# A change to a kernel

A Trainium2 kernel in raw Bass. Each change is traced through the code before it is run; then its result is given, and at the end why.

## The inputs

From the reference program:

~~~python
kernel_name = 'mk_gnn_preln_d2_gnn_r16_14cde9'
~~~

The reference program's inputs, by name, type and shape:

~~~text
x: float32 [3125, 256]
src: int32 [103125]
dst: int32 [103125]
edge_type_16: int32 [103125]
L0_gnn_W1: float32 [256, 256]
L0_gnn_b1: float32 [256]
L0_gnn_W2: float32 [256, 256]
L0_gnn_b2: float32 [256]
L0_gnn_W3: float32 [256, 256]
L0_gnn_b3: float32 [256]
L1_gnn_relvectors: float32 [16, 256]
L1_gnn_w_ih: float32 [768, 256]
L1_gnn_w_hh: float32 [768, 256]
L1_gnn_b_ih: float32 [768]
L1_gnn_b_hh: float32 [768]
~~~

## The kernel

This version passes the check below. Parts that the changes do not touch are left out, as marked.

~~~python
from contextlib import ExitStack
import concourse.bass as bass
from concourse import mybir
ALU = mybir.AluOpType
ACT = mybir.ActivationFunctionType
AX_X = mybir.AxisListType.X
F32, F16, I32 = mybir.dt.float32, mybir.dt.float16, mybir.dt.int32
RMAX = bass.bass_isa.ReduceOp.max
P = 128
EPS = 1e-5
BANK = 512
QUARTERS = 4
SUPER = QUARTERS * P
WINDOW = 20
# ... lines 15 to 17 left out
REL_ROW = 96
PACK, PACK_BITS = 5, 6
STEP_LEAST, STEP_MOST = 2, 5
OFFSET_LOADS, WORDS_AT = (11, 8, 7, 7, 8), (2, 4, 6, 8)
# ... lines 22 to 24 left out
GROUP = 4
REL_STAGES = 4
EARLY = 21
# ... lines 28 to 31 left out
LOADS = 4
BLOCK = 32
class Count:
    def __init__(self, sem, by=1):
        self.sem, self.by, self.n = sem, by, 0
    def up(self):
        self.n += self.by
        return self.sem, self.by
# ... lines 40 to 46 stand in the diff
    T = -(-N // P)
    TAIL = N - (T - 1) * P
    NS = -(-E // SUPER)
    Q = -(-NS // P)
    FULL = E // SUPER
# ... lines 52 to 55 left out
    CW = (N + WINDOW) // 2 * 2
    HALVES = D // P
    G = 3 * D
    CHUNK = BANK
    NC = -(-N // CHUNK)
# ... lines 61 to 66 left out
    SP, PE, DVE, ACTE, POOL = nc.sync, nc.tensor, nc.vector, nc.scalar, nc.gpsimd
    def rows(t):
        return P if t < T - 1 else TAIL
    with ExitStack() as ctx:
        def sb(name, shape, dt):
            return ctx.enter_context(nc.sbuf_tensor(name, shape, dt))
        def sem(name):
            return ctx.enter_context(nc.semaphore(name))
        count = sb("count", [P, T, CW], F16)
        node_a = sb("node_a", [P, T, 2, D], F16)
        node_b = sb("node_b", [P, T, 2, D], F16)
        params = sb("params", [P, (2 * HALVES + 3) * D], F32)
        weight = [params[:, i * HALVES * D:(i + 1) * HALVES * D].rearrange("p (f d) -> p f d", f=HALVES) for i in range(2)]
        bias = [params[:, (2 * HALVES + i) * D:(2 * HALVES + i + 1) * D] for i in range(3)]
# ... lines 81 to 87 stand in the diff
        stats = sb("stats", [P, 2, 6], F32)
        moments = sb("moments", [P, T, 2], F32)
        rstd = sb("rstd", [P, T], F32)
# ... lines 91 to 95 left out
        bounds = sb("bounds", [P, 8], F32)
        scales = sb("scales", [P, 8], F32)
# ... lines 98 to 100 left out
        ps = ctx.enter_context(nc.psum_tensor("ps", [P, 8, BANK], F32))
# ... lines 102 to 131 left out
        def aside(t, n, first=0):
# ... lines 133 to 146 left out
        w_early = [aside(i, 2 * HALVES * D).bitcast(F32).rearrange("p (f d) -> p f d", f=HALVES) for i in range(2)]
# ... lines 148 to 157 left out
        def piece(of, n, dt=F16):
# ... lines 159 to 187 left out
        NEAR, FAR = 3, 4
        PAIRED = T // 2
# ... lines 190 to 214 left out
        AHEAD = len(x1_tile)
        NH_BANK, H_BANK, RZ_BANK, NI_BANK = 2, 3, (4, 5), 6
# ... lines 217 to 225 left out
        w_in = [sem(f"w{i}_in") for i in range(3)]
# ... lines 227 to 231 left out
        dve_seq, act_seq = Count(sem("dve_seq")), Count(sem("act_seq"))
# ... lines 233 to 543 left out
        STATE_LOADS = P // BLOCK
# ... lines 545 to 688 left out
        (win_done, win_written, counts_done, hist_due, degrees_done, factors_ready,
# ... lines 690 to 696 stand in the diff
        x_turned, x_turned_out, x_weighted, tail_cleared = (sem(n) for n in ("x_turned", "x_turned_out", "x_weighted", "tail_cleared"))
        x_centred = [sem(f"x_centred{i}") for i in range(2)]
        ranks_counted, counts_out, columns_read = sem("ranks_counted"), sem("counts_out"), sem("columns_read")
# ... lines 700 to 706 stand in the diff
            "sums_done", "sums_out", "conv_done", "conv_read", "node_scaled", "node_high", "node_ready"))
        pair_mixed, pair_high, pair_ready, far_stored = (sem(n) for n in ("pair_mixed", "pair_high", "pair_ready", "far_stored"))
        far_in = [sem(f"far_in{c}") for c in range(FAR)]
# ... lines 710 to 715 stand in the diff
        x_again = [sem(f"x_again{k}") for k in range(XS)]
        x1_out = [sem(f"x1_out{k}") for k in range(XS)]
        chunks = [0, NC - 1, *range(1, NC - 1)]
        tiles_of = {c: list(range(c * CHUNK // P, min((c + 1) * CHUNK // P, T))) for c in range(NC)}
        order = [t for c in chunks for t in tiles_of[c]]
        place = {t: i for i, t in enumerate(order)}
        done_before = [sum(len(tiles_of[c]) for c in chunks[:i]) for i in range(NC + 1)]
# ... lines 723 to 729 left out
        LATER_TURNS = 8
# ... lines 731 to 773 left out
        def early_dram(first, end):
            size = P * 2 * D
            return flat_dram[first * size:end * size].rearrange("(t p d) -> p t d", p=P, d=2 * D)
# ... lines 777 to 831 left out
        def beside_pe(beat):
# ... lines 833 to 859 left out
            t = beat - WEIGH_AT
# ... lines 861 to 867 stand in the diff
                    PE.wait_ge(table_ready, t - 2)
                for f in range(HALVES):
                    last = PE.matmul(weighed(t)[0:m, :], turned_x(t)[:, f, 0:m], w_early[0][:, f, :], start=(f == 0), stop=(f == HALVES - 1))
# ... lines 871 to 900 left out
        def loops(op, first=0, end=T, engine=DVE):
# ... lines 902 to 1005 left out
        def scale_dve(step):
            TOP = 16.0
            one = 1 << 23
            if step == 0:
# ... lines 1010 to 1013 left out
                DVE.tensor_scalar(bounds[:, 2:3], fours[:, 4:5], TOP, 4.0, ALU.max, ALU.mult).then_inc(*dve_seq.up())
            elif step == 1:
                DVE.wait_ge(*dve_seq.now)
                DVE.scalar_tensor_tensor(out=bounds[:, 1:2], in0=fours[:, 1:2], scalar=bounds[:, 0:1], in1=fours[:, 3:4],
# ... lines 1018 to 1024 stand in the diff
                                  ALU.bitwise_and).then_inc(*dve_seq.up())
            elif step == 4:
# ... lines 1027 to 1088 left out
        def beside_act(beat):
            if beat == 6:
                ACTE.wait_ge(small_in, 48)
# ... lines 1092 to 1098 stand in the diff
                m = rows(t)
                ACTE.wait_ge(x_summed, min(t // 6, XG) + 1)
                ACTE.activation(h1[0:m, t, :], h1[0:m, t, :], ACT.Identity, bias=moments[0:m, t, 0:1], scale=2.0).then_inc(x_centred[0], 1)
# ... lines 1102 to 1114 left out
            if 0 <= t < T:
# ... lines 1116 to 1119 left out
                if t == T - 1:
                    ACTE.activation(node_a[:, t, :, :].rearrange("p a d -> p (a d)").rearrange("p (k c) -> p k c", c=P),
                                    ident16[:, :].unsqueeze(1).to_broadcast([P, 2 * HALVES, P]), ACT.Copy, scale=0.0).then_inc(tail_cleared, 1)
# ... lines 1123 to 1130 stand in the diff
            SP.dma_start(xt[1][:, :], spread(convs[0][1])).then_inc(bias1_in, 16)
            def store(u):
                SP.wait_ge(node_ready, u + 1)
                SP.dma_start(early_dram(u, u + 1)[:, 0, :], staged[u % 2].rearrange("p a d -> p (a d)")).then_inc(early_stored[u % 2], 16)
# ... lines 1135 to 1147 left out
            for g, (first, end) in enumerate(RELOADS):
                for u in range(stored, end):
                    store(u)
# ... lines 1151 to 1162 stand in the diff
            SP.wait_ge(conv_done, T)
            for c in range(CHAPTERS):
# ... lines 1165 to 1171 left out
                first = min(n, FULL - g0 * GROUP)
                SP.dma_start(chapter_starts[:, c % 2, 0:first], dst[g0 * GROUP * SUPER:(g0 * GROUP + first) * SUPER].rearrange("(p s e) -> p s e", p=1, e=SUPER)[:, :, 0],
# ... lines 1174 to 1180 stand in the diff
            return h % AGG_RING, max(h - AGG_RING + 1, 0)
        LOW_ROWS = [(TAIL, slice(0, REL_ROW - TAIL)), (REL_ROW + R, slice(REL_ROW - TAIL, TAIL))]
        DOUBLED = REL_ROW + R + TAIL - (REL_ROW - TAIL)
# ... lines 1184 to 1187 left out
        def sums_pe(h, nodes, c, f, tail_rows, sources, first, last, ready_at, between):
            cols = min(CHUNK, N - c * CHUNK)
            b, read = sums_bank(h)
            if first and read:
                PE.wait_ge(sums_out, read)
            for n, t in enumerate(sources):
                k = P if t < T - 1 else tail_rows
                if ready_at is not None:
                    PE.wait_ge(*ready_at(t))
                parts = range(1 if k == DOUBLED else 2)
                if k == DOUBLED and ready_at is not None:
                    PE.wait_ge(tail_doubled, 32)
                    PE.wait_ge(low_moved, 32)
                    PE.wait_ge(rel_rows_free, 1)
                for part in parts:
                    done = PE.matmul(ps[:, b, 0:cols], nodes[0:k, t, part, f * P:(f + 1) * P],
                                     count[0:k, t, c * CHUNK:c * CHUNK + cols],
                                     start=(first and n == 0 and part == 0), stop=(last and t == sources[-1] and part == parts[-1]))
                if last and t == sources[-1]:
                    done.then_inc(sums_done, 1)
                between(n)
        def with_tail(h, tail_rows, sources):
            return [T - 1, *sources] if h % 2 and tail_rows != REL_ROW + R else [*sources, T - 1]
        LATE = tiles_of[chunks[-1]]
        SOON = [t for t in order if t != T - 1 and t not in LATE]
        def first_sums_pe(h0, nodes, tail_rows, ready_at, between):
            for f in range(HALVES):
                sums_pe(h0 + f, nodes, chunks[0], f, tail_rows, SOON, True, False, ready_at, nothing if f else between)
            for f in range(HALVES):
                sums_pe(h0 + f, nodes, chunks[0], f, tail_rows, with_tail(h0 + f, tail_rows, LATE), False, True, ready_at, nothing)
        def conv_pe(j, i, t, at_col, sums):
# ... lines 1219 to 1229 stand in the diff
            PE.wait_ge(win_written, NS)
            PE.wait_ge(chunk_looped, 1)
            for u in range(EARLY, T):
                m = rows(u)
                PE.wait_ge(conv_read, u - OUT_SLOTS + 1)
                for t in range(T):
# ... lines 1236 to 1259 stand in the diff
                paired_sums_pe(p, paired_sums_next_pe)
            for n in range(gru_before(2), T):
                gru_pe(n)
        def convs_pe(layer, h0, i):
            c = chunks[i]
# ... lines 1265 to 1271 stand in the diff
                      tuple(block_sums_b)]
# ... lines 1273 to 1275 left out
        def columns_of(p, half):
            return slice(p * FREED + half * CHUNK, p * FREED + (half + 1) * CHUNK)
        def block(p, half, odd):
            return count[:, odd:T - 1:2, columns_of(p, half)]
        T1, B11, B21, B22, T2, T3, T4 = range(NEAR + FAR)
        OF_BLOCK = {T1: (1, 0), B11: (0, 0), B21: (0, 1), B22: (0, 1), T2: (1, 0), T3: (1, 0), T4: (1, 1)}
# ... lines 1282 to 1295 stand in the diff
            if which in (T2, T3):
# ... lines 1297 to 1331 left out
        def last_tail_pe(p):
            PE.wait_ge(*block_out_at(p, "t3"))
            tail_pe(p, T3, 1, 1).then_inc(last_done, 1)
        def paired_sums_first_pe(p):
# ... lines 1336 to 1342 stand in the diff
            product_pe(p, B11, early, True, next_of_first)
            product_pe(p, T1, early, True, nothing)
            product_pe(p, B21, early, True, nothing)
            PE.wait_ge(far_in[T4 - NEAR], 16)
# ... lines 1347 to 1370 left out
        def paired_sums_next_pe(p):
# ... lines 1372 to 1388 left out
            PE.wait_ge(*block_out_at(p, "t1"))
            PE.wait_ge(*step_at(p, "s4"))
            product_pe(p, B22, every, False, nothing)
# ... lines 1392 to 1398 stand in the diff
            gru_pe(n + 5)
            PE.wait_ge(*block_out_at(p, "t2"))
            PE.wait_ge(*step_at(p, "s3"))
            product_pe(p, T3, every, False, nothing).then_inc(product_done, 1)
# ... lines 1403 to 1430 left out
        def block_dve(p, which):
            blocks_of = block_sums[p % 2]
            to, of, plus, after = {"t1": (BLOCK_22, T1, first_sum, T1), "c11": (BLOCK_11, B21, first_sum, B21),
                                   "t2": (BLOCK_12, T2, first_sum, T2), "c12": (BLOCK_12, B22, blocks_of[BLOCK_12], B22),
# ... lines 1435 to 1441 stand in the diff
                                     op0=ALU.mult, op1=ALU.add).then_inc(block_out, 1)
        def node_factor_dve(i):
            DVE.tensor_scalar(dscale[:, :], dinv[:, :], scales[:, i:i + 1], None, ALU.mult).then_inc(*dve_seq.up())
            DVE.wait_ge(*dve_seq.now)
        def relu_tiles_dve(layer, tiles, first, nodes_next):
            for n, t in enumerate([*tiles, None]):
                if n:
                    before, j = tiles[n - 1], first + n - 1
                    mb, kb = rows(before), before % 2
                if t is not None:
                    m, k = rows(t), t % 2
                    DVE.wait_ge(conv_done, first + n + 1)
                    if first + n >= 2:
                        DVE.wait_ge(node_scaled, first + n - 1)
                    DVE.scalar_tensor_tensor(out=work[k][0:m, :], in0=ps[0:m, 4 + (first + n) % 4, 0:D], scalar=dinv[0:m, t:t + 1],
                                             in1=bias[layer][0:m, :], op0=ALU.mult, op1=ALU.add).then_inc(conv_read, 1)
                if n:
                    DVE.wait_ge(node_high, j + 1)
                    DVE.tensor_tensor(nodes_next[0:mb, before, 1, :], scaled[kb][0:mb, :], nodes_next[0:mb, before, 0, :],
                                      ALU.subtract).then_inc(node_ready, 1)
                if t is not None:
                    DVE.wait_ge(conv_read, first + n + 1)
                    if first + n >= 2:
                        DVE.wait_ge(node_ready, first + n - 1)
                    DVE.tensor_scalar(scaled[k][0:m, :], work[k][0:m, :], 0.0, dscale[0:m, t:t + 1],
                                      ALU.max, ALU.mult).then_inc(node_scaled, 1)
        def layers_dve():
# ... lines 1469 to 1475 left out
# ... lines 1476 to 1489 stand in the diff
                norm_dve(i, c)
            last = tiles_of[chunks[-1]]
# ... lines 1492 to 1507 left out
            for p in range(1, 3):
# ... lines 1509 to 1524 left out
                block_dve(p, "c22")
                gru_tile_dve(gru_order, gru_before(p) - 1)
# ... lines 1527 to 1533 stand in the diff
                first_sums_dve(c // 2)
# ... lines 1535 to 1545 left out
        def pair_mix_dve(i):
# ... lines 1547 to 1550 left out
            DVE.tensor_tensor(pair[:, 4, :], pair[:, 3, :], pair[:, 0, :], ALU.subtract).then_inc(*dve_seq.up())
            DVE.wait_ge(*dve_seq.now)
# ... lines 1553 to 1561 stand in the diff
        def norm_dve(nth, c):
            tiles = tiles_of[c]
            cols = slice(tiles[0], tiles[-1] + 1)
            for t in tiles:
                n = place[t]
                m, k, j, slot = rows(t), t % 2, 2 * T + n, n % XS
# ... lines 1568 to 1603 left out
        def node_high_act(j, t, nodes_next):
            m, k = rows(t), t % 2
            ACTE.wait_ge(node_scaled, j + 1)
            ACTE.activation(nodes_next[0:m, t, 0, :], scaled[k][0:m, :], ACT.Copy).then_inc(node_high, 1)
        def sums_act(h, to, cols, inverse_scale):
            ACTE.wait_ge(sums_done, h + 1)
            ACTE.activation(to[:, 0:cols], ps[:, sums_bank(h)[0], 0:cols], ACT.Copy, scale=inverse_scale).then_inc(sums_out, 1)
# ... lines 1611 to 1630 stand in the diff
                sums_act(h0 + HALVES * i, agg[:, 0, :], cols, scales[:, 4:5])
# ... lines 1632 to 1657 left out
        def norm_act(c, between):
# ... lines 1659 to 1672 left out
            for i in of:
                if i >= 2:
                    ACTE.wait_ge(pair_ready, 2 * (i - 1))
                    ACTE.wait_ge(state_turned, place[2 * i - 3] + 1 if i > PAIRS_BEFORE_TAIL + 1 else place[T - 1] + 1)
                    ACTE.wait_ge(node_ready, 2 * T + 1)
                for t in (2 * i, 2 * i + 1):
                    ACTE.activation(shaped_tile(t), x_tile[place[t] % XS][:, :].rearrange("p (f d) -> p f d", f=HALVES), ACT.Relu, bias=newt[:, 1, t:t + 1],
# ... lines 1680 to 1700 stand in the diff
                t, slot = order[n], n % XS
                if n >= XS:
                    SP.wait_ge(x1_shaped, n - XS + 1)
                    SP.wait_ge(x1_out[slot], 16 * (n // XS))
                SP.dma_start(x_tile[slot][0:rows(t), :], x[t * P:t * P + rows(t), :]).then_inc(x_again[slot], 16)
            for n in range(XS):
# ... lines 1707 to 1713 stand in the diff
                                     mixed_dram.rearrange("i p (c a d) -> p c i a d", c=FAR, a=2)[:, which - NEAR, :, :, :]).then_inc(far_in[which - NEAR], 16)
                for t in tiles_of[c]:
# ... lines 1716 to 1792 left out
        sums = early(HALVES * N).rearrange("p (f n) -> p f n", f=HALVES)
# ... lines 1794 to 1858 left out
        def each_edge_block(f, layer=None, table=None, relations=False):
            def block(k, nth, ids):
                block_sp(k, ids, table, relations)
                block_dve(k)
                block_pool(k, layer, table, relations)
                block_pe(k, nth, f, layer, table, relations)
# ... lines 1865 to 2015 left out
def kernel(**inputs):
# ... lines 2017 to 2030 left out
    out = nc.dram_tensor("out_0", shape, mb.dt.float32, kind="ExternalOutput").ap()
# ... lines 2032 to 2040 stand in the diff
~~~

## The check

Each version is built for the chip and then run in the instruction-level simulator with its race detector on. The run must end, and the outputs must be finite and agree with the reference within bounds. A version can fail by a data race, a semaphore race, a deadlock, NaN or inf, wrong values, a read of memory that it has not written, or a refusal by the build. The simulator fills memory that was never written with NaN and refuses most reads of bytes that still belong to an earlier tile.

## Change 1, to the kernel above

~~~diff
--- before.py
+++ after.py
@@ -40,7 +40,7 @@
     @property
     def now(self):
         return self.sem, self.n
-def program(nc, x, src, dst, rel, convs, relvec, w_ih_t, w_hh_t, b_ih, b_hh, x1_dram, table_dram, mixed_dram, h_dram, out):
+def program(nc, x, src, dst, rel, convs, relvec, w_ih_t, w_hh_t, b_ih, b_hh, x1_dram, table_dram, mixed_dram, second_dram, h_dram, out):
     N, D = x.shape
     E = src.shape[0]
     R = relvec.shape[0]
@@ -81,7 +81,8 @@
         agg = sb("agg", [P, HALVES, CHUNK], F32)
         pair_a = sb("pair_a", [P, 8, P], F32)
         work, scaled = ([pair_a[:, 4 * i + 2 * k:4 * i + 2 * k + 2, :].rearrange("p a d -> p (a d)") for k in range(2)] for i in range(2))
-        xt = [sb(f"xt{i}", [P, D], F32) for i in range(2)]
+        xt_both = sb("xt", [P, 2, D], F32)
+        xt = [xt_both[:, i, :] for i in range(2)]
         ident = sb("ident", [P, P], F32)
         ident16 = sb("ident16", [P, P], F16)
         ones16 = sb("ones16", [P, 1], F16)
@@ -690,7 +691,7 @@
          table_high, table_ready, tile_looped, chunk_looped) = (sem(n) for n in (
              "win_done", "win_written", "counts_done", "hist_due", "degrees_done",
              "factors_ready", "table_high", "table_ready", "tile_looped", "chunk_looped"))
-        w_early_in, bias1_in, small_in = [sem(f"w_early_in{i}") for i in range(2)], sem("bias1_in"), sem("small_in")
+        w_nodes_in, bias1_in, small_in = [sem(f"w_nodes_in{i}") for i in range(2)], sem("bias1_in"), sem("small_in")
         rel_counted, rel_out, rel_placed = (sem(n) for n in ("rel_counted", "rel_out", "rel_placed"))
         rel_stored = [sem(f"rel_stored{k}") for k in range(REL_STAGES)]
         chapter_in = [sem(f"chapter_in{k}") for k in range(2)]
@@ -700,7 +701,7 @@
         tail_zeroed, tail_doubled, low_moved, rel_rows_free = (sem(n) for n in ("tail_zeroed", "tail_doubled", "low_moved", "rel_rows_free"))
         early_stored = [sem(f"early_stored{k}") for k in range(2)]
         RELOADS = [(first, min(first + 6, EARLY)) for first in range(0, EARLY, 6)]
-        early_in = [sem(f"early_in{g}") for g in range(len(RELOADS))]
+        nodes_in = [sem(f"nodes_in{g}") for g in range(len(RELOADS))]
         abs_made, abs_summed, small_maxed, small_reduced, scales_ready = (sem(n) for n in (
             "abs_made", "abs_summed", "small_maxed", "small_reduced", "scales_ready"))
         sums_done, sums_out, conv_done, conv_read, node_scaled, node_high, node_ready = (sem(n) for n in (
@@ -710,6 +711,7 @@
         first_summed, product_done, last_done, rest_done, rest_out, first_out, block_out, step_made = (sem(n) for n in (
             "first_summed", "product_done", "last_done", "rest_done", "rest_out", "first_out", "block_out", "step_made"))
         rel_cleared, rel_again, rel_high, rel_table = (sem(n) for n in ("rel_cleared", "rel_again", "rel_high", "rel_table"))
+        parts_low, parts_stored = sem("parts_low"), sem("parts_stored")
         x1_added, norm_ready, x1_shaped = sem("x1_added"), sem("norm_ready"), sem("x1_shaped")
         x_tile = [xt[0][:, :], xt[1][:, :], weight[1][:, 0, :], weight[1][:, 1, :]]
         XS = len(x_tile)
@@ -861,7 +863,7 @@
             if 0 <= t < T:
                 m = rows(t)
                 if t == 0:
-                    PE.wait_ge(w_early_in[0], 16)
+                    PE.wait_ge(w_nodes_in[0], 16)
                     PE.wait_ge(x_turned_out, T)
                     PE.wait_ge(root_due.sem, 2)
                 elif t >= 3:
@@ -1018,7 +1020,8 @@
                                          op0=ALU.mult, op1=ALU.add).then_inc(*dve_seq.up())
             elif step == 2:
                 DVE.wait_ge(*dve_seq.now)
-                DVE.tensor_scalar(bounds[:, 0:2], bounds[:, 0:2], 1.0, None, ALU.max).then_inc(*dve_seq.up())
+                DVE.tensor_scalar(bounds[:, 0:1], bounds[:, 0:1], 1.0, 4.0, ALU.max, ALU.mult).then_inc(*dve_seq.up())
+                DVE.tensor_scalar(bounds[:, 1:2], bounds[:, 1:2], 1.0, None, ALU.max).then_inc(*dve_seq.up())
             elif step == 3:
                 DVE.wait_ge(*dve_seq.now)
                 DVE.tensor_scalar(bounds[:, 4:7].bitcast(I32), bounds[:, 0:3].bitcast(I32), 0x7F800000, None,
@@ -1092,7 +1095,7 @@
                 ACTE.activation(small_abs, small_early, ACT.Abs).then_inc(abs_made, 1)
             if beat in (4, 5):
                 i = beat - 4
-                ACTE.wait_ge(w_early_in[i], 16)
+                ACTE.wait_ge(w_nodes_in[i], 16)
                 ACTE.activation(agg[:, i, :].rearrange("p (f d) -> p f d", f=HALVES), w_early[i], ACT.Abs).then_inc(abs_made, 1)
             t = beat - CENTRE_AT
             if 0 <= t < T and t % 2 == 0:
@@ -1123,8 +1126,8 @@
                     ACTE.wait_ge(tail_cleared, 1)
                 ACTE.activation(node_a[0:m, t, 0, :], weighed(t)[0:m, :], ACT.Copy, scale=newt[0:m, 0, t:t + 1]).then_inc(table_high, 1)
         def build_sp():
-            SP.dma_start(w_early[0], convs[0][0].rearrange("(f p) d -> p f d", p=P)).then_inc(w_early_in[0], 16)
-            SP.dma_start(w_early[1], convs[1][0].rearrange("(f p) d -> p f d", p=P)).then_inc(w_early_in[1], 16)
+            SP.dma_start(w_early[0], convs[0][0].rearrange("(f p) d -> p f d", p=P)).then_inc(w_nodes_in[0], 16)
+            SP.dma_start(w_early[1], convs[1][0].rearrange("(f p) d -> p f d", p=P)).then_inc(w_nodes_in[1], 16)
             for i in range(2):
                 SP.dma_start(bias_early[:, i, :], convs[i][1].rearrange("(p f) -> p f", p=P)).then_inc(small_in, 16)
             SP.dma_start(rel_early, relvec.rearrange("r d -> (r d)").rearrange("(p d) -> p d", p=P)).then_inc(small_in, 16)
@@ -1151,12 +1154,10 @@
                 stored = max(stored, end)
                 for k in range(2):
                     SP.wait_ge(early_stored[k], 16 * len(range(k, end, 2)))
-                SP.dma_start(node_b[:, first:end, :, :].rearrange("p t a d -> p t (a d)"), early_dram(first, end)).then_inc(early_in[g], 16)
-            for i in (1, 0):
-                SP.dma_start(weight[i], convs[i or 2][0].rearrange("(f p) d -> p f d", p=P)).then_inc(w_in[i or 2], 16)
+                SP.dma_start(node_b[:, first:end, :, :].rearrange("p t a d -> p t (a d)"), early_dram(first, end)).then_inc(nodes_in[g], 16)
+            SP.dma_start(weight[1], convs[1][0].rearrange("(f p) d -> p f d", p=P)).then_inc(w_in[1], 16)
             for i in (1, 2):
                 SP.dma_start(bias[i], spread(convs[i][1])).then_inc(biases_in, 16)
-            SP.dma_start(xt[0][REL_ROW:REL_ROW + R, :], relvec).then_inc(rel_again, 16)
             def rel_rows_of(b, g0, g1):
                 first = b // 2 * 2 * WINDOW + b % 2
                 return rel_dram[g0:g1, first:first + 2 * R - 1:2, b * WINDOW:(b + 1) * WINDOW].rearrange("g r k -> r g k")
@@ -1174,7 +1175,7 @@
                              allow_slow_non_contiguous=True).then_inc(chapter_in[c % 2], 16)
                 if first < n:
                     SP.dma_start(chapter_starts[:, c % 2, first:n], dst[FULL * SUPER:FULL * SUPER + 1].rearrange("(p e) -> p e", p=1)).then_inc(chapter_in[c % 2], 16)
-        H_LAYER = HALVES * NC
+        H_THIRD = HALVES * 3
         PAIRS_BEFORE_TAIL = 2
         CONVS_AT = 3
         def sums_bank(h):
@@ -1219,11 +1220,11 @@
             m, b = rows(t), 4 + j % 4
             PE.wait_ge(conv_read, j - 3)
             for f in range(HALVES):
-                done = PE.matmul(ps[0:m, b, 0:D], sums[:, f, at_col:at_col + m], weight[i % 2][:, f, :], start=(f == 0),
+                done = PE.matmul(ps[0:m, b, 0:D], sums[f][:, at_col:at_col + m], weight[i % 2][:, f, :], start=(f == 0),
                                  stop=(f == HALVES - 1))
             done.then_inc(conv_done, 1)
         def first_ready(t):
-            return (early_in[t // 6], 16) if t < EARLY else (node_ready, t + 1)
+            return (nodes_in[t // 6], 16) if t < EARLY else (node_ready, t + 1)
         def nothing(n):
             pass
         def layers_pe():
@@ -1236,24 +1237,30 @@
                     last = PE.matmul(out_slot(u)[0:m, :], count[:, t, u * P:u * P + m], node_a[:, t, :, :].rearrange("p a d -> p (a d)"),
                                      start=(t == 0), stop=(t == T - 1))
                 last.then_inc(conv_done, 1)
-            def last_convs(layer):
-                def between(n):
-                    if n == CONVS_AT:
-                        convs_pe(layer, (layer - 1) * H_LAYER, NC - 1)
-                return between
-            for layer, nodes in ((1, node_b), (2, node_a)):
-                h0 = (layer - 1) * H_LAYER
-                tail_rows = REL_ROW if layer == 1 else DOUBLED
-                for i, c in enumerate(chunks):
-                    if layer == 2 and i == 0:
-                        first_sums_pe(h0, nodes, DOUBLED, lambda t: (node_ready, T + place[t] + 1), last_convs(1))
-                        continue
-                    for f in range(HALVES):
-                        h, ready_at = h0 + HALVES * i + f, None if i or f else first_ready
-                        sources = range(T - 1) if ready_at is None else [t for t in order if t != T - 1]
-                        sums_pe(h, nodes, c, f, tail_rows, with_tail(h, tail_rows, sources), True, True, ready_at, nothing)
-                        if f == 0 and i:
-                            convs_pe(layer, h0, i - 1)
+            def last_convs(n):
+                if n == CONVS_AT:
+                    half_convs_pe(PAIRS_OUT[-1], 1)
+            for i, c in enumerate(PLAIN):
+                for f in range(HALVES):
+                    h, ready_at = HALVES * i + f, None if i or f else first_ready
+                    sources = range(T - 1) if ready_at is None else [t for t in order if t != T - 1]
+                    sums_pe(h, node_b, c, f, REL_ROW, with_tail(h, REL_ROW, sources), True, True, ready_at, nothing)
+                    if f == 0 and i:
+                        convs_pe(1, 0, i - 1)
+            for p in PAIRS_OUT:
+                second_sums_pe(p)
+            for i, c in enumerate(chunks):
+                if i == 0:
+                    PE.wait_ge(*second_taken_at(PAIRS_OUT[-1], "c21"))
+                    first_sums_pe(H_THIRD, node_a, DOUBLED, lambda t: (node_ready, T + place[t] + 1), last_convs)
+                    continue
+                if c // 2 in PAIRS_OUT:
+                    PE.wait_ge(*second_step_at("a21" if c % 2 else "a12", c // 2))
+                for f in range(HALVES):
+                    h = H_THIRD + HALVES * i + f
+                    sums_pe(h, node_a, c, f, DOUBLED, with_tail(h, DOUBLED, range(T - 1)), True, True, None, nothing)
+                    if f == 0:
+                        convs_pe(2, H_THIRD, i - 1)
             PE.wait_ge(rel_placed, NS)
             paired_sums_pe(0, paired_sums_first_pe)
             for p in range(1, 3):
@@ -1265,7 +1272,7 @@
             PE.wait_ge(sums_out, h0 + HALVES * (i + 1))
             PE.wait_ge(w_in[layer], 16)
             for t in tiles_of[c]:
-                conv_pe(layer * T + place[t], layer, t, t * P - c * CHUNK, agg)
+                conv_pe(layer * T + place[t], layer, t, t * P - c * CHUNK, [agg[:, f, :] for f in range(HALVES)])
         gru_order = [*range(0, 8), T - 1, *range(8, T - 1)]
         first_sum, rest_sum = far_stage.rearrange("p c a d -> p (c a d)").bitcast(F32), pair_b[:, 0:2, :]
         block_sums = [(agg[:, 0, :], agg[:, 1, :], *(weight[f].rearrange("p f d -> p (f d)") for f in range(2))),
@@ -1282,14 +1289,188 @@
         PRODUCTS = [(T1, B11, B21, T4, T2, B22, T3), (B11, T1, B21, T2, B22, T4, T3)]
         BLOCKS_OUT = ("t1", "c11", "t2", "c12", "t3", "c21", "c22")
         STEPS = ("s2", "s4", "s3")
+        PLAIN, PAIRS_OUT = chunks[:3], (1, 2)
+        SECOND_PRODUCTS = (T1, B21, B11, T4, T2, B22, T3)
+        TAKEN, ADDED = ("t1", "c11", "c21"), ("c11", "c12", "tail", "b22", "c21", "c22")
+        SECOND_STEPS = [("s1", 1), ("s1", 2), ("s2", 1), ("s4", 1), ("s3", 1), ("s2", 2), ("s4", 2), ("y", 1), ("a12", 1), ("a21", 1),
+                        ("s3", 2), ("y", 2), ("a12", 2), ("a21", 2)]
+        second_11, second_12 = agg[:, 0, :], agg[:, 1, :]
+        second_21, second_22 = xt_both[:, :, :].rearrange("p a d -> p (a d)"), weight[0].rearrange("p f d -> p (f d)")
+        SLOT_P, SLOT_Q = 18, 12
+        PARTS, PART_PAIRS = 4, PAIRED // 4
+        PART_TILES = 2 * PART_PAIRS
+        PARTS_AT, HIGHS_AT = 10, (4, 16)
+        def tiles_a(first):
+            return node_a[:, first:first + PART_TILES, :, :].rearrange("p t a d -> p (t a d)")
+        def slot(first):
+            return tiles_a(first).rearrange("p (i a d) -> p i a d", a=2, d=P)
+        def second_place(p, which):
+            if p == 1:
+                return slot(SLOT_P if which in (T1, T2) else SLOT_Q)
+            if which in (T1, T2):
+                return slot(SLOT_P)
+            f = 1 if which == T4 else 0
+            return node_b[:, 0:T - 1:2, :, f * P:(f + 1) * P]
+        def second_table(p, which, i, part):
+            if which in (B11, B21, B22):
+                odd, f = int(which != B11), int(which == B22)
+                return node_b[:, 2 * i + odd, part, f * P:(f + 1) * P]
+            return second_place(p, which)[:, i, part, :]
+        SECOND_IN = {(1, T1): (nodes_in[0], 32), (1, T2): (nodes_in[0], 48), (2, T1): (nodes_in[0], 64), (2, T2): (nodes_in[0], 80),
+                     (1, T4): (nodes_in[1], 32), (1, T3): (nodes_in[1], 48), (2, T4): (nodes_in[2], 48), (2, T3): (nodes_in[3], 48)}
+        PART_ORDER = (T1, T3, T4, T2)
+        part_sums = tiles_a(PARTS_AT).bitcast(F32).rearrange("p (c n) -> p c n", c=4)
+        part_f16 = [tiles_a(first).rearrange("p (c i a d) -> p c i a d", c=4, a=2, d=P) for first in HIGHS_AT]
+        def second_product_at(p, which):
+            return product_done, 7 * (p - 1) + SECOND_PRODUCTS.index(which) + 1
+        def second_taken_at(p, which):
+            return first_out, 3 * (p - 1) + TAKEN.index(which) + 1
+        def second_added_at(p, which):
+            return block_out, 6 * (p - 1) + ADDED.index(which) + 1
+        def second_step_at(which, p):
+            return step_made, SECOND_STEPS.index((which, p)) + 1
+        SECOND_BANK = {T1: 0, T4: 0, B21: 1, B22: 1, B11: 2, T2: 2, T3: 2}
+        TAIL_SUMS = 3
+        def second_product_pe(p, which, start, tail_of):
+            half, odd = OF_BLOCK[which]
+            to = ps[:, SECOND_BANK[which], :]
+            for i in range(PAIRED):
+                for part in range(2):
+                    done = PE.matmul(to, second_table(p, which, i, part), count[:, 2 * i + odd, columns_of(p, half)],
+                                     start=(start and i == 0 and part == 0), stop=False, skip_group_check=True)
+            return second_tail_pe(p, to, *tail_of, False) if tail_of else done
+        def second_tail_pe(p, to, f, half, start):
+            for part in range(2):
+                done = PE.matmul(to, node_b[0:REL_ROW, T - 1, part, f * P:(f + 1) * P], count[0:REL_ROW, T - 1, columns_of(p, half)],
+                                 start=(start and part == 0), stop=(part == 1), skip_group_check=True)
+            return done
+        def second_sums_pe(p):
+            PE.wait_ge(*SECOND_IN[p, T1])
+            PE.wait_ge(*second_step_at("s1", p))
+            if p == 1:
+                PE.wait_ge(sums_out, 4)
+            else:
+                PE.wait_ge(*second_taken_at(p - 1, "c21"))
+            second_product_pe(p, T1, True, None).then_inc(product_done, 1)
+            if p == 1:
+                convs_pe(1, 0, 2)
+            else:
+                half_convs_pe(p - 1, 1)
+                PE.wait_ge(*second_added_at(p - 1, "b22"))
+            second_product_pe(p, B21, True, (0, 0)).then_inc(product_done, 1)
+            if p > 1:
+                PE.wait_ge(*second_added_at(p - 1, "c22"))
+            second_product_pe(p, B11, True, None).then_inc(product_done, 1)
+            second_tail_pe(p, ps[:, TAIL_SUMS, :], 1, 1, True)
+            PE.wait_ge(*SECOND_IN[p, T4])
+            PE.wait_ge(*second_taken_at(p, "t1"))
+            second_product_pe(p, T4, True, (0, 1)).then_inc(product_done, 1)
+            PE.wait_ge(*SECOND_IN[p, T2])
+            PE.wait_ge(*second_step_at("s2", p))
+            PE.wait_ge(*second_added_at(p, "c11"))
+            second_product_pe(p, T2, False, None).then_inc(product_done, 1)
+            PE.wait_ge(*second_taken_at(p, "c11"))
+            PE.wait_ge(*second_step_at("s4", p))
+            second_product_pe(p, B22, True, (1, 0)).then_inc(product_done, 1)
+            PE.wait_ge(*SECOND_IN[p, T3])
+            PE.wait_ge(*second_step_at("s3", p))
+            PE.wait_ge(*second_added_at(p, "c12"))
+            second_product_pe(p, T3, False, None).then_inc(product_done, 1)
+            half_convs_pe(p, 0)
+        def half_convs_pe(p, half):
+            c = 2 * p + half
+            PE.wait_ge(*second_added_at(p, "c22" if half else "b22"))
+            PE.wait_ge(w_in[1], 16)
+            for t in tiles_of[c]:
+                conv_pe(T + place[t], 1, t, t * P - c * CHUNK, [second_21, second_22] if half else [second_11, second_12])
+        def parts_dve(b):
+            tiles = slice(b * PART_TILES, (b + 1) * PART_TILES)
+            if b:
+                DVE.wait_ge(parts_low, b)
+            for g, (first, end) in enumerate(RELOADS):
+                if first < tiles.stop and end > tiles.start:
+                    DVE.wait_ge(nodes_in[g], 16)
+            if tiles.stop > EARLY:
+                DVE.wait_ge(node_ready, T)
+            for odd in range(2):
+                of = node_b[:, tiles.start + odd:tiles.stop:2, :, :].rearrange("p i a (f d) -> p i a f d", f=HALVES)
+                to = part_sums[:, 2 * odd:2 * odd + 2, :].rearrange("p f (i d) -> p i f d", i=PART_PAIRS)
+                DVE.tensor_tensor(to, of[:, :, 0, :, :], of[:, :, 1, :, :], ALU.add).then_inc(*dve_seq.up())
+            b11, b12, b21, b22 = (part_sums[:, c, :] for c in range(4))
+            DVE.wait_ge(*dve_seq.now)
+            DVE.tensor_tensor(b11, b12, b11, ALU.subtract).then_inc(*dve_seq.up())
+            DVE.tensor_tensor(b12, b12, b22, ALU.subtract).then_inc(*dve_seq.up())
+            DVE.wait_ge(*dve_seq.now)
+            DVE.tensor_tensor(b22, b22, b11, ALU.subtract).then_inc(*dve_seq.up())
+            DVE.wait_ge(*dve_seq.now)
+            DVE.tensor_tensor(b21, b21, b22, ALU.subtract).then_inc(pair_mixed, 1)
+        def parts_rows(b, part):
+            return part_f16[b % 2][:, :, :, part, :].rearrange("p c i d -> p (c i) d")
+        def parts_low_dve(b):
+            DVE.wait_ge(pair_high, b + 1)
+            DVE.tensor_tensor(parts_rows(b, 1), part_sums.rearrange("p c (i d) -> p (c i) d", d=P), parts_rows(b, 0), ALU.subtract).then_inc(parts_low, 1)
+        def parts_high_act(b):
+            ACTE.wait_ge(pair_mixed, b + 1)
+            if b >= 2:
+                ACTE.wait_ge(parts_stored, 16 * (b - 1))
+            ACTE.activation(parts_rows(b, 0), part_sums.rearrange("p c (i d) -> p (c i) d", d=P), ACT.Copy).then_inc(pair_high, 1)
+        def parts_store_act(b):
+            ACTE.wait_ge(parts_low, b + 1)
+            size = PART_PAIRS * 2 * P
+            ACTE.dma_start(second_dram[:, :, b * size:(b + 1) * size].rearrange("c p n -> p c n"),
+                           part_f16[b % 2].rearrange("p c i a d -> p c (i a d)")).then_inc(parts_stored, 16)
+        def second_load_act(p, which):
+            to = second_place(p, which)
+            of = second_dram[PART_ORDER.index(which), :, :].rearrange("p (i a d) -> p i a d", a=2, d=P)
+            if (p, which) in ((2, T4), (2, T3)):
+                for part in range(2):
+                    ACTE.dma_start(to[:, :, part, :], of[:, :, part, :]).then_inc(SECOND_IN[p, which][0], 16)
+            else:
+                ACTE.dma_start(to, of).then_inc(SECOND_IN[p, which][0], 16)
+        def second_take_act(p, which):
+            to, of = {"t1": (second_22, T1), "c11": (second_11, B21), "c21": (second_21, T4)}[which]
+            ACTE.wait_ge(*second_product_at(p, of))
+            if which == "c11":
+                ACTE.wait_ge(conv_done, T + done_before[chunks.index(2 * p - 1 if p == 1 else 2 * p - 2) + 1])
+            elif p == 1:
+                ACTE.wait_ge(conv_read, T)
+            else:
+                ACTE.wait_ge(conv_done, T + done_before[chunks.index(2 * p - 1) + 1])
+            ACTE.activation(to, ps[:, SECOND_BANK[of], :], ACT.Copy, scale=scales[:, 3:4]).then_inc(first_out, 1)
+        def second_step_dve(which, p):
+            a11, y, x, a22 = block(p, 0, 0), block(p, 0, 1), block(p, 1, 0), block(p, 1, 1)
+            to, of, op = {"s1": (x, a22, ALU.add), "s2": (x, a11, ALU.subtract), "s4": (y, x, ALU.subtract), "s3": (x, a22, ALU.subtract),
+                          "y": (y, x, ALU.add), "a12": (y, a22, ALU.add), "a21": (x, a11, ALU.add)}[which]
+            n = SECOND_STEPS.index((which, p))
+            if which == "s1":
+                DVE.wait_ge(conv_done, T)
+                DVE.wait_ge(tile_looped, EARLY)
+                DVE.wait_ge(*dve_seq.now)
+            else:
+                DVE.wait_ge(*second_product_at(p, {"s2": T1, "s4": B21, "s3": T2}.get(which, T3)))
+            if n:
+                DVE.wait_ge(step_made, n)
+            DVE.tensor_tensor(to, to, of, op).then_inc(step_made, 1)
+        def second_add_dve(p, which):
+            to, bank, plus, after = {"c11": (second_11, SECOND_BANK[B11], second_11, B11), "c12": (second_12, SECOND_BANK[T2], second_22, T2),
+                                     "tail": (second_22, TAIL_SUMS, second_22, T4), "b22": (second_12, SECOND_BANK[B22], second_12, B22),
+                                     "c21": (second_21, SECOND_BANK[T3], second_21, T3), "c22": (second_22, SECOND_BANK[T3], second_22, T3)}[which]
+            DVE.wait_ge(*second_product_at(p, after))
+            DVE.wait_ge(*second_taken_at(p, {"c11": "c11", "c21": "c21"}.get(which, "t1")))
+            if which == "c12":
+                DVE.wait_ge(conv_done, T + done_before[chunks.index(2 * p - 1 if p == 1 else 2 * p - 2) + 1])
+            if which in ("tail", "b22", "c22"):
+                DVE.wait_ge(*second_added_at(p, {"tail": "c12", "b22": "c12", "c22": "tail"}[which]))
+            DVE.scalar_tensor_tensor(out=to, in0=ps[:, bank, :], scalar=scales[:, 3:4], in1=plus,
+                                     op0=ALU.mult, op1=ALU.add).then_inc(block_out, 1)
         def product_at(p, which):
             if which == "last":
                 return last_done, p + 1
-            return product_done, 7 * p + PRODUCTS[p > 0].index(which) + 1
+            return product_done, 14 + 7 * p + PRODUCTS[p > 0].index(which) + 1
         def block_out_at(p, which):
-            return block_out, 7 * p + BLOCKS_OUT.index(which) + 1
+            return block_out, 12 + 7 * p + BLOCKS_OUT.index(which) + 1
         def step_at(p, which):
-            return step_made, 3 * p + STEPS.index(which) + 1
+            return step_made, 14 + 3 * p + STEPS.index(which) + 1
         def bank_of(p, which):
             if which in (T1, B22):
                 return 1
@@ -1336,7 +1517,7 @@
             early, late = range(EARLY_PAIRS), range(EARLY_PAIRS, PAIRED)
             def next_of_first(n):
                 if n == CONVS_AT:
-                    convs_pe(2, H_LAYER, NC - 1)
+                    convs_pe(2, H_THIRD, NC - 1)
                 if n + 1 < EARLY_PAIRS:
                     PE.wait_ge(pair_ready, 2 * (n + 2))
             PE.wait_ge(pair_ready, 2)
@@ -1392,7 +1573,7 @@
             tail_pe(p, B22, 1, 0).then_inc(product_done, 1)
             gru_pe(n + 2)
             gru_pe(n + 3)
-            PE.wait_ge(first_out, p + 1)
+            PE.wait_ge(first_out, 6 + p + 1)
             product_pe(p, T4, every, True, nothing)
             tail_pe(p, T4, 0, 1).then_inc(product_done, 1)
             gru_pe(n + 4)
@@ -1435,7 +1616,7 @@
                                    "t3": (BLOCK_21, T3, first_sum, T3), "c21": (BLOCK_21, T4, blocks_of[BLOCK_21], T4),
                                    "c22": (BLOCK_22, T3, blocks_of[BLOCK_22], "last")}[which]
             DVE.wait_ge(*product_at(p, after))
-            DVE.wait_ge(first_out, p + 1)
+            DVE.wait_ge(first_out, 6 + p + 1)
             if which in ("c12", "c21", "c22"):
                 DVE.wait_ge(*block_out_at(p, {"c12": "t2", "c21": "t3", "c22": "t1"}[which]))
             DVE.scalar_tensor_tensor(out=blocks_of[to], in0=ps[:, bank_of(p, of), :], scalar=scales[:, 5:6], in1=plus,
@@ -1476,14 +1657,45 @@
             DVE.wait_ge(node_scaled, T)
             node_factor_dve(1)
             DVE.wait_ge(biases_in, 32)
-            for i, c in enumerate(chunks):
-                relu_tiles_dve(1, tiles_of[c], T + done_before[i], node_a)
+            def relu_chunk(c):
+                relu_tiles_dve(1, tiles_of[c], T + done_before[chunks.index(c)], node_a)
+            for b in range(2):
+                parts_dve(b)
+                second_step_dve("s1", b + 1)
+                parts_low_dve(b)
+            parts_dve(2)
+            parts_low_dve(2)
+            relu_chunk(PLAIN[0])
+            parts_dve(3)
+            parts_low_dve(3)
+            relu_chunk(PLAIN[1])
+            for p in PAIRS_OUT:
+                second_step_dve("s2", p)
+                relu_chunk(PLAIN[2] if p == 1 else 2 * p - 1)
+                second_step_dve("s4", p)
+                if p == 2:
+                    second_step_dve("y", 1)
+                second_add_dve(p, "c11")
+                if p == 2:
+                    second_step_dve("a12", 1)
+                    second_step_dve("a21", 1)
+                second_add_dve(p, "c12")
+                second_step_dve("s3", p)
+                second_add_dve(p, "tail")
+                second_add_dve(p, "b22")
+                second_add_dve(p, "c21")
+                second_add_dve(p, "c22")
+                relu_chunk(2 * p)
+            relu_chunk(2 * PAIRS_OUT[-1] + 1)
             relation = slice(REL_ROW, REL_ROW + R)
             DVE.wait_ge(conv_done, 2 * T)
             DVE.memset(node_b[:, T - 1, :, :], 0.0).then_inc(rel_cleared, 1)
+            second_step_dve("y", 2)
             DVE.wait_ge(rel_high, 1)
             DVE.scalar_tensor_tensor(out=node_b[relation, T - 1, 1, :], in0=xt[0][relation, :], scalar=scales[relation, 2:3],
                                      in1=node_b[relation, T - 1, 0, :], op0=ALU.mult, op1=ALU.subtract).then_inc(rel_table, 1)
+            second_step_dve("a12", 2)
+            second_step_dve("a21", 2)
             for i, c in enumerate(chunks):
                 if i + 1 < NC:
                     loops_dve(i, c)
@@ -1527,7 +1739,7 @@
             for n in range(gru_before(2), T):
                 gru_tile_dve(gru_order, n)
         def loops_dve(i, c):
-            DVE.wait_ge(sums_done, H_LAYER + HALVES * (i + 1))
+            DVE.wait_ge(sums_done, H_THIRD + HALVES * (i + 1))
             loops(ALU.subtract, tiles_of[c][0], tiles_of[c][-1] + 1).then_inc(chunk_looped, 1)
             if c % 2:
                 DVE.wait_ge(chunk_looped, 2 + i)
@@ -1553,9 +1765,9 @@
             DVE.tensor_tensor(pair[:, 6, :], pair[:, 2, :], pair[:, 4, :], ALU.subtract).then_inc(pair_mixed, 1)
         def pair_low_dve(i):
             pair, to = pairs[i % 2], far_of(i)
-            DVE.wait_ge(pair_high, 2 * i + 1)
+            DVE.wait_ge(pair_high, PARTS + 2 * i + 1)
             DVE.tensor_tensor(near[:, :, i, 1, :], pair[:, 0:NEAR, :], near[:, :, i, 0, :], ALU.subtract).then_inc(pair_ready, 1)
-            DVE.wait_ge(pair_high, 2 * i + 2)
+            DVE.wait_ge(pair_high, PARTS + 2 * i + 2)
             DVE.tensor_tensor(to[:, :, 1, :], pair[:, NEAR:NEAR + FAR, :], to[:, :, 0, :], ALU.subtract).then_inc(pair_ready, 1)
         def far_of(i):
             return far_stage if i < EARLY_PAIRS else far[:, :, i, :, :]
@@ -1611,20 +1823,52 @@
         def layers_act():
             for u in range(EARLY, T):
                 out_shape_act(u)
-            for i, c in enumerate(chunks):
-                if i:
-                    for t in tiles_of[chunks[i - 1]]:
-                        node_high_act(T + place[t], t, node_a)
+            def highs(c):
+                for t in tiles_of[c]:
+                    node_high_act(T + place[t], t, node_a)
+            def sums_of(i, f):
+                if i and f == 0:
                     ACTE.wait_ge(conv_done, T + done_before[i])
-                for f in range(HALVES):
-                    sums_act(HALVES * i + f, agg[:, f, :], min(CHUNK, N - c * CHUNK), scales[:, 3:4])
-            for t in tiles_of[chunks[NC - 1]]:
-                node_high_act(T + place[t], t, node_a)
+                sums_act(HALVES * i + f, agg[:, f, :], min(CHUNK, N - chunks[i] * CHUNK), scales[:, 3:4])
+            parts_high_act(0)
+            parts_store_act(0)
+            sums_of(0, 0)
+            for b in (1, 2):
+                parts_high_act(b)
+                parts_store_act(b)
+            sums_of(0, 1)
+            highs(PLAIN[0])
+            for f in range(HALVES):
+                sums_of(1, f)
+            parts_high_act(3)
+            parts_store_act(3)
+            sums_of(2, 0)
+            highs(PLAIN[1])
+            ACTE.wait_ge(parts_stored, 16 * PARTS)
+            second_load_act(1, T1)
+            second_load_act(1, T4)
+            sums_of(2, 1)
+            second_load_act(2, T4)
+            for p in PAIRS_OUT:
+                second_take_act(p, "t1")
+                second_load_act(p, T2)
+                highs(PLAIN[2] if p == 1 else 2 * p - 1)
+                second_take_act(p, "c11")
+                if p == 2:
+                    ACTE.wait_ge(*second_product_at(p, B11))
+                    second_load_act(p, T3)
+                second_take_act(p, "c21")
+                if p == 1:
+                    second_load_act(p, T3)
+                    ACTE.wait_ge(*second_product_at(p, T2))
+                    second_load_act(p + 1, T1)
+                highs(2 * p)
+            highs(2 * PAIRS_OUT[-1] + 1)
             relation = slice(REL_ROW, REL_ROW + R)
             ACTE.wait_ge(rel_cleared, 1)
             ACTE.wait_ge(rel_again, 16)
             ACTE.activation(node_b[relation, T - 1, 0, :], xt[0][relation, :], ACT.Copy, scale=scales[relation, 2:3]).then_inc(rel_high, 1)
-            h0 = H_LAYER
+            h0 = H_THIRD
             for i, c in enumerate(chunks):
                 cols = min(CHUNK, N - c * CHUNK)
                 ACTE.wait_ge(conv_done, 2 * T + done_before[i])
@@ -1680,21 +1924,24 @@
                                     scale=newt[:, 0, t:t + 1]).then_inc(x1_shaped, 1)
             for i in of:
                 pair = pairs[i % 2]
-                ACTE.wait_ge(pair_mixed, i + 1)
+                ACTE.wait_ge(pair_mixed, PARTS + i + 1)
                 ACTE.activation(near[:, :, i, 0, :], pair[:, 0:NEAR, :], ACT.Copy).then_inc(pair_high, 1)
                 if i < EARLY_PAIRS:
                     ACTE.wait_ge(far_stored, 16 * i)
                 else:
-                    ACTE.wait_ge(sums_done, 2 * H_LAYER)
+                    ACTE.wait_ge(sums_done, H_THIRD + HALVES * NC)
                 ACTE.activation(far_of(i)[:, :, 0, :], pair[:, NEAR:NEAR + FAR, :], ACT.Copy).then_inc(pair_high, 1)
                 if between and i == of[0]:
                     between()
         def layers_sp():
             SP.wait_ge(conv_done, T)
-            SP.wait_ge(sums_done, H_LAYER)
+            SP.wait_ge(*second_product_at(PAIRS_OUT[-1], T3))
             to_low_rows(count[:, T - 1, 0:N], count[0:TAIL, T - 1, 0:N], tail_doubled)
             SP.wait_ge(node_ready, T + place[T - 1] + 1)
             to_low_rows(node_a[:, T - 1, 0, :], node_a[0:TAIL, T - 1, 1, :], low_moved)
+            SP.wait_ge(conv_done, 2 * T)
+            SP.dma_start(xt[0][REL_ROW:REL_ROW + R, :], relvec).then_inc(rel_again, 16)
+            SP.dma_start(weight[0], convs[2][0].rearrange("(f p) d -> p f d", p=P)).then_inc(w_in[2], 16)
             SP.wait_ge(rel_table, 1)
             SP.wait_ge(rel_placed, NS)
             def load_x(n):
@@ -1707,7 +1954,7 @@
                 load_x(n)
             for c in chunks:
                 if c == chunks[-1]:
-                    SP.wait_ge(sums_done, 2 * H_LAYER)
+                    SP.wait_ge(sums_done, H_THIRD + HALVES * NC)
                     SP.wait_ge(far_stored, 16 * EARLY_PAIRS)
                     for which in (T4, T2, B22, T3):
                         SP.dma_start(far[:, which - NEAR, 0:EARLY_PAIRS, :, :],
@@ -2032,9 +2279,10 @@
     x1 = nc.dram_tensor("x1_scratch", shape, mb.dt.float32, kind="Internal").ap()
     table = nc.dram_tensor("table_scratch", shape, mb.dt.float32, kind="Internal").ap()
     state = nc.dram_tensor("state_scratch", (-(-shape[0] // P) * P * shape[1],), mb.dt.float32, kind="Internal").ap()
+    second = nc.dram_tensor("second_scratch", (4, 128, 3072), mb.dt.float16, kind="Internal").ap()
     mixed = nc.dram_tensor("mixed_scratch", (10, 128, 1024), mb.dt.float16, kind="Internal").ap()
     convs = [(ap[f"L0_gnn_W{i}"], ap[f"L0_gnn_b{i}"]) for i in (1, 2, 3)]
     program(nc, ap["x"], ap["src"], ap["dst"], ap["edge_type_16"], convs, ap["L1_gnn_relvectors"], ap["L1_gnn_w_ih"],
-            ap["L1_gnn_w_hh"], ap["L1_gnn_b_ih"], ap["L1_gnn_b_hh"], x1, table, mixed, state, out)
+            ap["L1_gnn_w_hh"], ap["L1_gnn_b_ih"], ap["L1_gnn_b_hh"], x1, table, mixed, second, state, out)
     result = run_bass_kernel_spmd(nc, [arrays], core_ids=[0])
     return result.results[0]["out_0"]
~~~

### Trace

1. Hunks in order.
 - Signature and DRAM: `second_dram`, fp16 (4,128,3072), added.
 - `xt` becomes slices of `xt_both`; `early_in` renamed `nodes_in`, `w_early_in` renamed `w_nodes_in`; new `parts_low`, `parts_stored`.
 - `scale_dve` step 2: bound 0 gains a factor 4.
 - `build_sp`: the `weight[0]` and `relvec` loads move into `layers_sp`.
 - `H_LAYER` becomes `H_THIRD` = 6; `conv_pe` takes a list.
 - `layers_pe`: layer 1 does three plain chunks, then `second_sums_pe(1)` and `(2)`.
 - New helpers on PE, DVE and ACT, using PSUM banks 0-3, node_a tiles 4-23, agg, xt and weight[0].
 - Offsets 14, 12, 14, 6 and PARTS on shared counters.
 - `layers_dve`, `layers_act`, `layers_sp` reordered.

2. Shapes. 3072 = PAIRED*2*128 gives PAIRED 12, T 25, NC 7, chunks [0,6,1,2,3,4,5], so PLAIN is [0,6,1]. Each part covers 6 tiles: 3072 fp16, or 1536 fp32 = 4*384. `slot` has 12*2*128 = 3072. All views fit.

3. Algebra. With E0=a11, O0=y, E1=x, O1=a22, the steps give x=S1, x=S2, y=S4, then x=A21-A11. `y` plus x gives A12-A22, `a12` adds a22, and `a21` adds a11: both blocks are restored. The tables end as T1, -T3, -T4, T2, matching `PART_ORDER`. Bank 2 holds P1, then P1+P6, then adds P7; the adds yield all four blocks, and the tails (0,0), (0,1), (1,0), (1,1) each land once. The values agree.

4. Counters. Takes number 6, adds 12, products 14, steps 14, pair_high and pair_mixed 4 each. The offsets match. DVE emits the steps as `SECOND_STEPS` lists them: s1,s1,s2,s4,s3,s2,s4,y,a12,a21,s3,y,a12,a21. Layer 2 ends at sums_done 6+14 = 20, as waited.

5. PSUM. AGG_RING is left out. `PE.wait_ge(sums_out, 4)` before bank 0 fits a ring of 3, where h=3 last used bank 0. `convs_pe(1,0,2)` waits for 6 before bank 1, and c22 of pair 1 frees bank 2 for pair 2. Before h=6 in bank 0, PE waits for the c21 take; bank 1 is covered by b22 through `half_convs_pe(2,0)`, and bank 2 by `last_convs`. T2 waits for c11 added and T3 for c12 added, so the open accumulation is read between writes. Under that ring size the banks are ordered.

6. Do table loads overwrite live tiles? Slot P (18-23) is reloaded for (1,T2) after the t1 take, for (2,T1) after product T2, and for (2,T2) after the next take. Slot Q gets (1,T3) after the c21 take. (2,T4) overwrites even tiles' second half of node_b after sums_done 6; no product uses raw B12. (2,T3) overwrites B11 after `second_product_at(p, B11)`. Highs of chunk 3 (tiles 12-15) follow T1 of pair 2, hence T3 of pair 1. Highs of chunk 4 depend on conv_done from `half_convs_pe(2,0)`, after T2 and T3. These close.

7. Load semaphores. nodes_in[0] reaches 32, 48, 64, 80, each load issued after the product that waited for the former one. nodes_in[2] and [3] get two halves but the wait is for 48, the full total. No mixed wait there.

8. agg, xt, weight[0]. The c11 take and c12 add wait for the convolutions that read agg. t1 and c21 of pair 2 wait for chunk 3's convolutions. `relvec` and the layer 2 `weight[0]` arrive after conv_done 2T, and readers use rel_again and w_in[2]. Ordered.

9. Cycle? ACT emits parts 0, sum, parts 1-2, sum, highs of chunk 0, sums, parts 3. DVE's parts 3 comes after relu of chunk 0, whose convolution needs sums_out 2 and whose low needs those highs; both precede on ACT. PE's T3 of pair 1 needs its load (after the c21 take) and s3 (after c12). Pair 2 likewise advances. No cycle in the printed lines.

10. In `parts_dve`, `b11` reads b12 and the next DVE operation writes b12 with no wait between. This is a write after read on one engine, reader first. ScalarE/VectorE queues are FIFO by the Trainium skill's PSUM page, and its VectorE page's stale cases concern a read after a write. A lesser risk.

11. Stores of the parts. `parts_high_act(b)` for b>=2 does `ACTE.wait_ge(parts_stored, 16 * (b - 1))`, then rewrites part_f16[b % 2]. ACT's order is high 0, store 0, sums_of(0,0), high 1, store 1, high 2. At high 2 the threshold is 16. Store 0 and store 1 have both been issued, each with `.then_inc(parts_stored, 16)`. Between them ACT waits on sums_done, pair_mixed and parts_low, none of which follows store 0's completion.

12. Could queue order close it? The Trainium skill's DMA page states that completion is not FIFO per issuing engine, and that two DMAs in flight on one semaphore can fill each other's count. Up to 16 engines each add 1, so say 10 from store 0 and 6 from store 1 give 16. Then high 2 overwrites tiles 4-9 while store 0 still reads them. DVE's low 2 waits only for pair_high 3, which inherits the fault.

13. Does something else prove store 0 finished? Nothing else waits on parts_stored before `ACTE.wait_ge(parts_stored, 16 * PARTS)`. At high 3 the threshold is 32 with stores 0, 1 and 2 issued, the same ambiguity for slot 1. The older code separates such slots: `early_stored[k]`, `rel_stored[k]`, `x1_out[k]`; far_stored instead waits for every earlier store (16*i). The final wait for 64 is a full total and is sound.

14. Weighing: the algebra, counts, banks and slot reuse hold. The wait at high 2 can be met by increments of either store on every build of this program, so a semaphore race is the forecast. The buffer overwrite is its consequence, and the write-after-read in `parts_dve` ranks below.

Verdict before the run: it fails with a semaphore race (chance of passing: 24 in 100).

### Result

The version failed with a semaphore race.

~~~text
SemaphoreRace: Activation (I-17228) waits for semaphore $244 parts_stored >= 16, which can be met by Activation (I-17219) (incremented it to 16) and also by Activation (I-17225) (incremented it to 32): on hardware the wait may pass after either.
~~~

## Trying a fix

Step 11 found this fault. I-17228 is the wait at high 2 for `parts_stored >= 16`; I-17219 and I-17225 are stores 0 and 1, whose totals are 16 and 32. Step 13 names high 3. Each wait must count every store issued so far: `16 * b`.

~~~diff
--- before.py
+++ after.py
@@ -1413,5 +1413,5 @@
             ACTE.wait_ge(pair_mixed, b + 1)
             if b >= 2:
-                ACTE.wait_ge(parts_stored, 16 * (b - 1))
+                ACTE.wait_ge(parts_stored, 16 * b)
             ACTE.activation(parts_rows(b, 0), part_sums.rearrange("p c (i d) -> p (c i) d", d=P), ACT.Copy).then_inc(pair_high, 1)
         def parts_store_act(b):
~~~

High 2 waits for 32 with stores 0 and 1 issued, and high 3 for 48 with stores 0 to 2 issued, so each threshold is a full total and later stores are ordered after the wait. All the stores counted precede the wait in ACT's order, so no cycle appears, and no semaphore is added. The remaining risk is a second fault hidden by this one among the many reused tiles and left-out lines. Chance of passing: 77 in 100.

The patched version passed the check.

The run confirms that full totals at high 2 and high 3 remove the race, and no second fault showed; the patched version was not run on a chip. The fault is cured with more order than needed: high 2 now also waits for store 1, and high 3 for store 2, though each rewrites the other slot. Store 1 can no longer overlap high 2, nor store 2 high 3; store 0 can still overlap high 1. One semaphore per slot would keep all three overlaps.

## Why change 1 failed

The deciding rule is in the message and in the Trainium skill's DMA page: completion is not FIFO per issuing engine, and two DMAs in flight on one semaphore can fill each other's count. Nothing orders store 1 after the end of store 0, so with both issued only their full total on this semaphore shows that store 0 has landed. A chip could thus put wrong bytes in `second_dram`; no run here showed that. Nothing protected these lines earlier, because the change brought in the part stores and their semaphore together.

The trace in hindsight. Step 11 decided it, with step 12 for the DMA rule and step 13 for high 3. Step 5 rests on an assumed ring of 3, since AGG_RING is left out. The patched version keeps those banks, the reloads of steps 6 and 7 and the other waits of step 9 unchanged, so its pass settles them for the simulator. The write after read of step 10, `b11` reading b12 before b12 is rewritten, also stands in the patched version. The checker accepts it; its order on a chip was not run.

To carry over. When several DMAs increment one semaphore, list at each wait on it the DMAs that may already be issued. If the threshold is below their full total, the wait proves that the counted DMAs finished only where each uncounted one is ordered after the counted increments.
